# A change to a kernel

A Trainium2 kernel in Tile for eight cores. Each change is traced through the code before it is run; then its result is given, and at the end why.

## The inputs

From the reference program:

~~~python
kernel_name = 'mk_flamingo_gated_d1_seqx_r2_437b8b'
~~~

The reference program's inputs, by name, type and shape, before any split over the cores:

~~~text
x: bfloat16 [8, 1024, 512]
ctx_768: bfloat16 [8, 1024, 384]
g_xattn: bfloat16 [1]
g_ffn: bfloat16 [1]
L0_xattn_Wq: bfloat16 [512, 512]
L0_xattn_Wk: bfloat16 [384, 512]
L0_xattn_Wv: bfloat16 [384, 512]
L0_xattn_Wo: bfloat16 [512, 512]
L0_xattn_bo: bfloat16 [512]
L0_ffn_Wq: bfloat16 [512, 512]
L0_ffn_bq: bfloat16 [512]
L0_ffn_Wk: bfloat16 [512, 512]
L0_ffn_bk: bfloat16 [512]
L0_ffn_Wv: bfloat16 [512, 512]
L0_ffn_bv: bfloat16 [512]
L0_ffn_Wp: bfloat16 [512, 512]
L0_ffn_bp: bfloat16 [512]
L0_ffn_Wr: bfloat16 [15, 512]
L0_ffn_br: bfloat16 [15]
L0_ffn_Ws: bfloat16 [2, 512]
L0_ffn_bs: bfloat16 [2]
L0_ffn_temperature: bfloat16 [16, 1, 1]
L0_ffn_query_embedding: bfloat16 [16, 1, 32]
~~~

## The kernel

This version passes the check below.

~~~python
from concourse import bass, mybir
from concourse.masks import make_identity
BF = mybir.dt.bfloat16
F32 = mybir.dt.float32
I32 = mybir.dt.int32
AF = mybir.ActivationFunctionType
ALU = mybir.AluOpType
AX = mybir.AxisListType
GROUPS = [list(range(8))]
LN_EPS = 1e-5
F_SHIFT = -28.0
R_LO = 1e-30
R_HI = 1e25
def input_shard_spec():
    allc = ("core_a", "core_b", "hbm")
    return {"x": (allc, None, None), "ctx_768": (allc, None, None)}
def exact_path(tc, ins, out):
    nc = tc.nc
    V, S, T, G, SP = nc.vector, nc.scalar, nc.tensor, nc.gpsimd, nc.sync
    gd = nc.dram_tensor("gath_exact", [8, 128, 4096], BF)
    def bcast(ap, p=128):
        return ap.unsqueeze(0).to_broadcast([p] + list(ap.shape))
    with tc.sbuf_pool(name="ec", bufs=1) as ec, tc.sbuf_pool(name="ew", bufs=2) as ew, \
            tc.psum_pool(name="es", bufs=2) as es, tc.psum_pool(name="et", bufs=1) as et, \
            tc.psum_pool(name="em", bufs=2) as em:
        def load(nm, shape, src, tag=None):
            t = ec.tile(shape, BF, name=nm, tag=tag or nm)
            SP.dma_start(out=t[:], in_=src)
            return t
        def load_w(nm, a):
            return load("e_" + nm, [128, a, 512], ins[nm][:, :].rearrange("(a p) o -> p a o", p=128), tag=f"wl{a}")
        def load_b(nm, ap, n):
            return load("e_" + nm, [128, n], bcast(ap))
        x_sb = load("e_x", [128, 8, 512], ins["x"][0].rearrange("(t p) d -> p t d", p=128))
        c_sb = load("e_c", [128, 8, 384], ins["ctx_768"][0].rearrange("(t p) d -> p t d", p=128))
        ident = ec.tile([128, 128], BF, name="e_id")
        make_identity(nc, ident[:])
        nhalf = ec.tile([128, 16], F32, name="e_nh")
        V.memset(nhalf[:], -0.5)
        g2 = ec.tile([128, 2], BF, name="e_g2")
        SP.dma_start(out=g2[:, 0:1], in_=bcast(ins["g_xattn"][:]))
        SP.dma_start(out=g2[:, 1:2], in_=bcast(ins["g_ffn"][:]))
        tg = ec.tile([128, 2], F32, name="e_tg")
        S.activation(tg[:], g2[:], AF.Exp, scale=2.0)
        V.tensor_scalar(tg[:], tg[:], 1.0, None, op0=ALU.add)
        V.reciprocal(tg[:], tg[:])
        V.tensor_scalar(tg[:], tg[:], -2.0, 1.0, op0=ALU.mult, op1=ALU.add)
        tm = load_b("L0_ffn_temperature", ins["L0_ffn_temperature"][:, 0, 0], 16)
        sp = ec.tile([128, 16], F32, name="e_sp")
        V.scalar_tensor_tensor(sp[:], tm[:], -1.0, tm[:], op0=ALU.mult, op1=ALU.min)
        S.activation(sp[:], sp[:], AF.Exp)
        S.activation(sp[:], sp[:], AF.Ln, bias=1.0)
        V.scalar_tensor_tensor(sp[:], tm[:], 0.0, sp[:], op0=ALU.max, op1=ALU.add)
        V.tensor_scalar(sp[:], sp[:], 32.0 ** -0.5, None, op0=ALU.mult)
        def tpose(dst, srcs, p=128):
            pt = et.tile([128, 8, 128], BF, name="e_tp")
            for i, s in enumerate(srcs):
                T.transpose(pt[:, i, 0:p], s, ident[0:p, 0:p])
            V.tensor_copy(dst, pt[:, 0:len(srcs), 0:p])
        def rows_T(dst, src, n):
            for t in range(8):
                tpose(dst[:, :, t * 128:(t + 1) * 128], [src[:, t, i * 128:(i + 1) * 128] for i in range(n)])
        def norm_T(dst, src):
            for t in range(8):
                st = ew.tile([128, 6], F32, name="e_st")
                mv = ew.tile([128, 2], F32, name="e_mv")
                V.bn_stats(st[:], src[:, t, :])
                V.bn_aggr(mv[:], st[:])
                rs = ew.tile([128, 1], F32, name="e_rs")
                G.tensor_scalar(rs[:], mv[:, 1:2], 1.0, LN_EPS, op0=ALU.mult, op1=ALU.add)
                G.tensor_tensor(rs[:], rs[:], nhalf[:, 0:1], op=ALU.pow)
                xn = ew.tile([128, 512], BF, name="e_xn")
                V.tensor_scalar(xn[:], src[:, t, :], mv[:, 0:1], rs[:], op0=ALU.subtract, op1=ALU.mult)
                tpose(dst[:, :, t * 128:(t + 1) * 128], [xn[:, i * 128:(i + 1) * 128] for i in range(4)])
        def cols(dst, w, n, src):
            for ct in range(4):
                for c in range(2):
                    p = em.tile([128, 512], F32, name="e_pj")
                    for i in range(n):
                        T.matmul(p[:], w[:, i, ct * 128:(ct + 1) * 128], src[:, i, c * 512:(c + 1) * 512],
                                 start=i == 0, stop=i == n - 1)
                    V.tensor_copy(dst[:, ct, c * 512:(c + 1) * 512], p[:])
        def rows(src, w, n, evac):
            for t in range(8):
                p = em.tile([128, 512], F32, name="e_pj")
                for i in range(n):
                    T.matmul(p[:], src[:, i, t * 128:(t + 1) * 128], w[:, i, :], start=i == 0, stop=i == n - 1)
                evac(t, p)
        def attend(dst, qT, kT, v, nh, hd, scale):
            for t in range(8):
                for h in range(nh):
                    r0, ct = (h * hd) % 128, (h * hd) // 128
                    s = es.tile([128, 1024], F32, name="e_s")
                    for c in range(2):
                        T.matmul(s[:, c * 512:(c + 1) * 512], qT[r0:r0 + hd, ct, t * 128:(t + 1) * 128],
                                 kT[r0:r0 + hd, ct, c * 512:(c + 1) * 512], start=True, stop=True)
                    nb = ew.tile([128, 1], F32, name="e_nb")
                    V.tensor_reduce(nb[:], s[:], axis=AX.X, op=ALU.max)
                    V.tensor_scalar(nb[:], nb[:], -scale, None, op0=ALU.mult)
                    p = ew.tile([128, 1024], BF, name="e_p")
                    sm = ew.tile([128, 1], F32, name="e_sm")
                    S.activation(p[:], s[:], AF.Exp, bias=nb[:], scale=scale, accum_out=sm[:])
                    V.reciprocal(sm[:], sm[:])
                    pT = ew.tile([128, 8, 128], BF, name="e_pT")
                    tpose(pT[:], [p[:, k * 128:(k + 1) * 128] for k in range(8)])
                    o = em.tile([128, 512], F32, name="e_pj")
                    for k in range(8):
                        T.matmul(o[:, 0:hd], pT[:, k, :], v[:, k, h * hd:(h + 1) * hd], start=k == 0, stop=k == 7)
                    V.tensor_scalar(dst[:, t, h * hd:(h + 1) * hd], o[:, 0:hd], sm[:], None, op0=ALU.mult)
        cT = ec.tile([128, 3, 1024], BF, name="e_cT")
        xT = ec.tile([128, 4, 1024], BF, name="e_xT")
        qT = ec.tile([128, 4, 1024], BF, name="e_qT")
        kT = ec.tile([128, 4, 1024], BF, name="e_kT")
        v = ec.tile([128, 8, 512], BF, name="e_v")
        o = ec.tile([128, 8, 512], BF, name="e_o")
        x2 = ec.tile([128, 8, 512], F32, name="e_x2")
        rows_T(cT, c_sb, 3)
        norm_T(xT, x_sb)
        cols(qT, load_w("L0_xattn_Wq", 4), 4, xT)
        cols(kT, load_w("L0_xattn_Wk", 3), 3, cT)
        rows(cT, load_w("L0_xattn_Wv", 3), 3, lambda t, p: V.tensor_copy(v[:, t, :], p[:]))
        attend(o, qT, kT, v, 8, 64, 64 ** -0.5)
        rows_T(xT, o, 4)
        bo = load_b("L0_xattn_bo", ins["L0_xattn_bo"][:], 512)
        def add_x(t, p):
            V.tensor_tensor(x2[:, t, :], p[:], bo[:], op=ALU.add)
            V.scalar_tensor_tensor(x2[:, t, :], x2[:, t, :], tg[:, 0:1], x_sb[:, t, :], op0=ALU.mult, op1=ALU.add)
        rows(xT, load_w("L0_xattn_Wo", 4), 4, add_x)
        norm_T(xT, x2)
        def load_wT(nm):
            w = load_w(nm, 4)
            wT = ec.tile([128, 4, 512], BF, name="e_wT", tag="wT")
            for it in range(4):
                tpose(wT[:, it, :].rearrange("p (a o) -> p a o", a=4), [w[:, a, it * 128:(it + 1) * 128] for a in range(4)])
            return wT
        bias = {n: load_b(f"L0_ffn_{n}", ins[f"L0_ffn_{n}"][:], 512) for n in ("bq", "bk", "bv", "bp")}
        qe = load_b("L0_ffn_query_embedding", ins["L0_ffn_query_embedding"][:, 0, :].flatten(), 512)
        def heads(ap):
            return ap.rearrange("p (h d) -> p h d", d=32)
        def q_row(t, p):
            q = ew.tile([128, 512], F32, name="e_q")
            V.tensor_tensor(q[:], p[:], bias["bq"][:], op=ALU.add)
            sq = ew.tile([128, 512], F32, name="e_sq")
            V.tensor_tensor(sq[:], q[:], q[:], op=ALU.mult)
            n = ew.tile([128, 16], F32, name="e_n")
            V.tensor_reduce(n[:], heads(sq[:]), axis=AX.X, op=ALU.add)
            G.tensor_tensor(n[:], n[:], nhalf[:], op=ALU.pow)
            V.tensor_tensor(heads(q[:]), heads(q[:]), n[:].unsqueeze(2).to_broadcast([128, 16, 32]), op=ALU.mult)
            V.tensor_tensor(o[:, t, :], q[:], qe[:], op=ALU.add)
        rows(xT, load_wT("L0_ffn_Wq"), 4, q_row)
        rows_T(qT, o, 4)
        def k_row(t, p):
            q = ew.tile([128, 512], F32, name="e_q")
            V.tensor_tensor(q[:], p[:], bias["bk"][:], op=ALU.add)
            V.tensor_tensor(heads(o[:, t, :]), heads(q[:]), sp[:].unsqueeze(2).to_broadcast([128, 16, 32]), op=ALU.mult)
        rows(xT, load_wT("L0_ffn_Wk"), 4, k_row)
        rows_T(kT, o, 4)
        rows(xT, load_wT("L0_ffn_Wv"), 4, lambda t, p: V.tensor_tensor(v[:, t, :], p[:], bias["bv"][:], op=ALU.add))
        attend(o, qT, kT, v, 16, 32, 1.0)
        rows_T(xT, o, 4)
        wrs = ec.tile([17, 512], BF, name="e_wrs")
        SP.dma_start(out=wrs[0:15, :], in_=ins["L0_ffn_Wr"][:, :])
        SP.dma_start(out=wrs[15:17, :], in_=ins["L0_ffn_Ws"][:, :])
        brs = ec.tile([128, 17], BF, name="e_brs")
        SP.dma_start(out=brs[:, 0:15], in_=bcast(ins["L0_ffn_br"][:]))
        SP.dma_start(out=brs[:, 15:17], in_=bcast(ins["L0_ffn_bs"][:]))
        wrsT = ec.tile([128, 4, 17], BF, name="e_wrsT")
        tpose(wrsT[:], [wrs[:, i * 128:(i + 1) * 128] for i in range(4)], 17)
        g = ec.tile([128, 8], F32, name="e_g")
        def gate(t, p):
            l = ew.tile([128, 17], F32, name="e_l")
            V.tensor_tensor(l[:], p[:, 0:17], brs[:], op=ALU.add)
            m8 = ew.tile([128, 8], F32, name="e_m8")
            V.max(m8[:], l[:, 0:15])
            m2 = ew.tile([128, 1], F32, name="e_m2")
            V.tensor_reduce(m2[:], l[:, 15:17], axis=AX.X, op=ALU.max)
            e = ew.tile([128, 20], F32, name="e_e")
            V.tensor_scalar(e[:, 0:15], l[:, 0:15], m8[:, 0:1], None, op0=ALU.subtract)
            V.tensor_scalar(e[:, 15:18], m8[:, 0:3], m8[:, 0:1], None, op0=ALU.subtract)
            V.tensor_scalar(e[:, 18:20], l[:, 15:17], m2[:], None, op0=ALU.subtract)
            S.activation(e[:], e[:], AF.Exp)
            sm = ew.tile([128, 3], F32, name="e_s3")
            V.tensor_reduce(sm[:, 0:1], e[:, 0:15], axis=AX.X, op=ALU.add)
            V.tensor_reduce(sm[:, 1:2], e[:, 18:20], axis=AX.X, op=ALU.add)
            V.tensor_reduce(sm[:, 2:3], e[:, 15:18], axis=AX.X, op=ALU.add)
            V.reciprocal(sm[:, 0:2], sm[:, 0:2])
            sw = ew.tile([128, 2], F32, name="e_sw")
            V.tensor_scalar(sw[:], e[:, 18:20], sm[:, 1:2], None, op0=ALU.mult)
            a = ew.tile([128, 2], F32, name="e_a")
            V.tensor_tensor(a[:, 0:1], sm[:, 2:3], sm[:, 0:1], op=ALU.mult)
            V.scalar_tensor_tensor(a[:, 0:1], a[:, 0:1], 3.0, sw[:, 1:2], op0=ALU.mult, op1=ALU.mult)
            V.tensor_reduce(a[:, 1:2], sw[:], axis=AX.X, op=ALU.add)
            V.scalar_tensor_tensor(a[:, 0:1], a[:, 1:2], sw[:, 0:1], a[:, 0:1], op0=ALU.mult, op1=ALU.add)
            V.tensor_scalar(g[:, t:t + 1], a[:, 0:1], 2.0, None, op0=ALU.mult)
        for t in range(8):
            p = em.tile([128, 512], F32, name="e_pj")
            for i in range(4):
                T.matmul(p[:, 0:17], xT[:, i, t * 128:(t + 1) * 128], wrsT[:, i, :], start=i == 0, stop=i == 3)
            gate(t, p)
        def fin(t, p):
            q = ew.tile([128, 512], F32, name="e_q")
            V.scalar_tensor_tensor(q[:], p[:], g[:, t:t + 1], bias["bp"][:], op0=ALU.mult, op1=ALU.add)
            V.scalar_tensor_tensor(o[:, t, :], q[:], tg[:, 1:2], x2[:, t, :], op0=ALU.mult, op1=ALU.add)
        rows(xT, load_wT("L0_ffn_Wp"), 4, fin)
        with tc.collective(replica_groups=GROUPS, shared_outs=[gd[:, :, :]], sems=1) as cc:
            (recv,) = cc.sems
            inc = cc.remote_dma_broadcast_einops(gd[:, :, :], o[:].rearrange("p t c -> p (t c)"),
                                                 remote_sem=recv, repeat="R p f -> S R p f")
            cc.wait_inc(recv, inc, acquire=[gd[:, :, :]])
        for r in range(8):
            SP.dma_start(out=out[r, :, :].rearrange("(t p) d -> p t d", p=128),
                         in_=gd[r, :, :].rearrange("p (t d) -> p t d", d=512))
def kernel(tc, ins, outs):
    nc = tc.nc
    out = outs[0]
    with tc.sbuf_pool(name="fl", bufs=1) as fl:
        bad = main_path(tc, ins, out, fl)
    with tc.If(bad != 0):
        exact_path(tc, ins, out)
def main_path(tc, ins, out, fl):
    nc = tc.nc
    V, S, T, G, SP = nc.vector, nc.scalar, nc.tensor, nc.gpsimd, nc.sync
    x_d = ins["x"][0]
    c_d = ins["ctx_768"][0]
    from contextlib import ExitStack
    with ExitStack() as es:
        cst = es.enter_context(tc.sbuf_pool(name="cst", bufs=1))
        wk = es.enter_context(tc.sbuf_pool(name="wk", bufs=2))
        pp = es.enter_context(tc.sbuf_pool(name="pp", bufs=14))
        ps = es.enter_context(tc.psum_pool(name="ps", bufs=1))
        ring = {"s": [0, 2], "av": [6], "mm": [7, 5, 4]}
        turn = {"s": 0, "av": 0, "mm": 0}
        def bank(kind, shape, dt):
            r = ring[kind]
            b = r[turn[kind] % len(r)]
            turn[kind] += 1
            n = "x".join(str(v) for v in shape[1:]) + ("b" if dt == BF else "")
            nm = f"{kind}{b}_{n}"
            return ps.tile(shape, dt, name=nm, tag=nm, offset=b * 2048)
        x_sb = cst.tile([128, 8, 512], BF, name="x_sb", tag="G0")
        x2 = cst.tile([128, 8, 512], F32, name="x2")
        cT = cst.tile([128, 3, 1024], BF, name="cT", tag="Y")
        xnT = cst.tile([128, 8, 4, 128], BF, name="xnT", tag="G1")
        wq = cst.tile([128, 4, 512], BF, name="wq", tag="B")
        wkk = cst.tile([128, 3, 512], BF, name="wkk")
        wv = cst.tile([128, 3, 512], BF, name="wv")
        wo = cst.tile([128, 4, 512], BF, name="wo")
        qT = cst.tile([128, 4, 1024], BF, name="qT", tag="G2")
        kT = cst.tile([128, 4, 1024], BF, name="kT", tag="G3")
        vx = cst.tile([128, 8, 8, 66], BF, name="vx")
        fkT = cst.tile([128, 4, 1024], BF, name="fkT")
        vf = cst.tile([128, 8, 16, 34], BF, name="vf")
        wT = [cst.tile([128, 4, 512], BF, name=f"wT{i}") for i in range(4)]
        wrsT = cst.tile([128, 4, 17], BF, name="wrsT")
        wrs = cst.tile([17, 512], BF, name="wrs")
        ident = cst.tile([128, 128], BF, name="ident")
        ones = cst.tile([128, 128], BF, name="ones")
        bo_b = cst.tile([128, 512], BF, name="bo_b")
        bq_b = cst.tile([128, 512], BF, name="bq_b")
        bv_b = cst.tile([128, 512], BF, name="bv_b")
        bp_b = cst.tile([128, 512], BF, name="bp_b")
        qe_b = cst.tile([128, 512], BF, name="qe_b")
        brs_b = cst.tile([128, 17], BF, name="brs_b")
        bk_c = cst.tile([128, 4], BF, name="bk_c")
        bk_f = cst.tile([128, 4], F32, name="bk_f")
        tm_r = cst.tile([128, 16], BF, name="tm_r")
        spk = cst.tile([128, 4], F32, name="spk")
        sp1 = cst.tile([128, 16], F32, name="sp1")
        bps = cst.tile([128, 512], F32, name="bps")
        bos = cst.tile([128, 512], F32, name="bos")
        g2 = cst.tile([128, 2], BF, name="g2")
        tg = cst.tile([128, 2], F32, name="tg")
        eps = cst.tile([128, 1], F32, name="eps")
        rr = cst.tile([128, 192], F32, name="rr")
        rx = rr[:, 0:64].rearrange("p (c a q h) -> p c a q h", c=4, a=4, q=2)
        rf = rr[:, 64:192].rearrange("p (c a q h) -> p c a q h", c=4, a=4, q=2)
        def bcast(ap, p=128):
            return ap.unsqueeze(0).to_broadcast([p] + list(ap.shape))
        SP.dma_start(out=x_sb[:, 0, :], in_=x_d[0:128, :])
        S.dma_start(out=x_sb[:, 1, :], in_=x_d[128:256, :])
        G.dma_start(out=tm_r[:], in_=bcast(ins["L0_ffn_temperature"][:, 0, 0]))
        G.dma_start(out=g2[:, 0:1], in_=bcast(ins["g_xattn"][:]))
        G.dma_start(out=g2[:, 1:2], in_=bcast(ins["g_ffn"][:]))
        wk_d = ins["L0_xattn_Wk"][:, :].rearrange("(a p) o -> p a o", p=128)
        wq_d = ins["L0_xattn_Wq"][:, :].rearrange("(a p) o -> p a o", p=128)
        S.dma_start(out=wkk[:, :, 0:128], in_=wk_d[:, :, 0:128])
        S.dma_start(out=wq[:, :, 0:128], in_=wq_d[:, :, 0:128])
        for lo, hi in ((0, 256), (256, 512), (512, 1024)):
            SP.dma_start_transpose(out=cT[:, :, lo:hi], in_=c_d[lo:hi, :])
        S.dma_start(out=wkk[:, :, 128:512], in_=wk_d[:, :, 128:512])
        S.dma_start(out=wq[:, :, 128:512], in_=wq_d[:, :, 128:512])
        SP.dma_start(out=wv[:], in_=ins["L0_xattn_Wv"][:, :].rearrange("(a p) o -> p a o", p=128))
        SP.dma_start(out=x_sb[:, 2:4, :], in_=x_d[256:512, :].rearrange("(t p) c -> p t c", p=128))
        SP.dma_start(out=x_sb[:, 4:8, :], in_=x_d[512:1024, :].rearrange("(t p) c -> p t c", p=128))
        for i, nm in ((0, "Wk"), (2, "Wq"), (1, "Wv"), (3, "Wp")):
            SP.dma_start_transpose(out=wT[i][:], in_=ins["L0_ffn_" + nm][:, :])
        SP.dma_start(out=wo[:], in_=ins["L0_xattn_Wo"][:, :].rearrange("(a p) o -> p a o", p=128))
        SP.dma_start(out=bo_b[:], in_=bcast(ins["L0_xattn_bo"][:]))
        with nc.allow_non_contiguous_dma(reason="tiny per-partition parameters"):
            SP.dma_start(out=bk_c[:], in_=ins["L0_ffn_bk"][:].rearrange("(t p) -> p t", p=128))
        SP.dma_start(out=bp_b[:], in_=bcast(ins["L0_ffn_bp"][:]))
        SP.dma_start(out=bq_b[:], in_=bcast(ins["L0_ffn_bq"][:]))
        SP.dma_start(out=qe_b[:], in_=bcast(ins["L0_ffn_query_embedding"][:, 0, :].flatten()))
        SP.dma_start(out=bv_b[:], in_=bcast(ins["L0_ffn_bv"][:]))
        SP.dma_start(out=wrs[0:15, :], in_=ins["L0_ffn_Wr"][:, :])
        SP.dma_start(out=wrs[15:17, :], in_=ins["L0_ffn_Ws"][:, :])
        SP.dma_start(out=brs_b[:, 0:15], in_=bcast(ins["L0_ffn_br"][:]))
        SP.dma_start(out=brs_b[:, 15:17], in_=bcast(ins["L0_ffn_bs"][:]))
        make_identity(nc, ident[:])
        V.memset(eps[:], LN_EPS)
        V.memset(ones[:], 1.0)
        junk = wk.tile([128, 512], BF, name="junk", tag="osf")
        V.memset(junk[:], 0.0)
        G.memset(vx[:, :, :, 64:65], 1.0)
        G.memset(vf[:, :, :, 32:33], 1.0)
        def transpose(dst, srcs, eng=None):
            n = len(srcs)
            p = bank("mm", [128, 8, 128], BF)
            for i, v in enumerate(srcs):
                T.transpose(p[:, i, :], v, ident[:])
            src = p[:, 0:n, :]
            if len(dst.shape) == 4:
                src = src.rearrange("p (a b) c -> p a b c", a=dst.shape[1])
            (S.copy if eng is S else V.tensor_copy)(dst, src)
        xn = {}
        def ln_a(src, c, i, key):
            if i == 0:
                xn[(key, c)] = (wk.tile([128, 2, 2], F32, name="mv", bufs=4), wk.tile([128, 2], F32, name="rs", bufs=4))
            mv, rs = xn[(key, c)]
            st = wk.tile([128, 6], F32, name="st", bufs=4)
            V.bn_stats(st[:], src[:, 2 * c + i, :])
            V.bn_aggr(mv[:, i, :], st[:])
        def ln_rs(c, key):
            mv, rs = xn[(key, c)]
            S.activation(rs[:], mv[:, :, 1], AF.Ln, bias=eps[:])
            S.activation(rs[:], rs[:], AF.Exp, scale=-0.5)
        def ln_b(src, c, key):
            mv, rs = xn.pop((key, c))
            v = xn[(key, c)] = wk.tile([128, 2, 512], BF, name="xn")
            for i in range(2):
                V.tensor_scalar(v[:, i, :], src[:, 2 * c + i, :], mv[:, i, 0:1], rs[:, i:i + 1], op0=ALU.subtract,
                                op1=ALU.mult)
        def crossbar(dst, src, c):
            SP.dma_start_transpose(out=dst[:, 2 * c:2 * c + 2].rearrange("p i k q -> p (i k) q"),
                                   in_=src[:].rearrange("p i c -> p (i c)"))
        def x_lna(c):
            ln_a(x_sb, c, 0, "x")
            ln_a(x_sb, c, 1, "x")
        def x_lnb(c):
            ln_b(x_sb, c, "x")
        def x_lnc(c):
            crossbar(xnT, xn.pop(("x", c)), c)
        def x_lnc0(i, eng=None):
            transpose(xnT[:, i], [xn[("x", 0)][:, i, k * 128:(k + 1) * 128] for k in range(4)], eng)
        def x_res(t):
            G.tensor_tensor(x2[:, t, :], x_sb[:, t, :], bos[:], op=ALU.add)
        def x_q(ct0, n, c, eng=None):
            p = bank("mm", [128, 2, 256], F32)
            for j in range(n):
                ct = ct0 + j
                for i in range(4):
                    T.matmul(p[:, j, :].rearrange("p (a b) -> p a b", a=2), wq[:, i, ct * 128:(ct + 1) * 128],
                             xnT[:, 2 * c:2 * c + 2, i, :],
                             start=i == 0, stop=i == 3, skip_group_check=True)
            (S.copy if eng is S else V.tensor_copy)(qT[:, ct0:ct0 + n, c * 256:(c + 1) * 256], p[:, 0:n, :])
        def x_k(ct, c, eng=None):
            p = bank("mm", [128, 512], F32)
            for i in range(3):
                T.matmul(p[:], wkk[:, i, ct * 128:(ct + 1) * 128], cT[:, i, c * 512:(c + 1) * 512],
                         start=i == 0, stop=i == 2)
            (S.copy if eng is S else V.tensor_copy)(kT[:, ct, c * 512:(c + 1) * 512], p[:])
        def x_k2(ct, c, eng=None):
            p = bank("mm", [128, 256], F32)
            for i in range(3):
                T.matmul(p[:], wkk[:, i, ct * 128:(ct + 1) * 128], cT[:, i, c * 256:(c + 1) * 256],
                         start=i == 0, stop=i == 2)
            (S.copy if eng is S else V.tensor_copy)(kT[:, ct, c * 256:(c + 1) * 256], p[:])
        def x_v(t, eng=None):
            p = bank("mm", [128, 512], F32)
            for i in range(3):
                T.matmul(p[:], cT[:, i, t * 128:(t + 1) * 128], wv[:, i, :], start=i == 0, stop=i == 2)
            (S.copy if eng is S else V.tensor_copy)(vx[:, t, :, 0:64], p[:].rearrange("p (h d) -> p h d", d=64))
        def wrs_transpose():
            p = bank("mm", [128, 4, 18], BF)
            for i in range(4):
                T.transpose(p[:, i, 0:17], wrs[:, i * 128:(i + 1) * 128], ident[0:17, 0:17])
            V.tensor_copy(wrsT[:], p[:, :, 0:17])
        P = {}
        acc = {}
        row0 = [0, 256, 512, 768, 896]
        ntile = [2, 2, 2, 1, 1]
        osb = {}
        late = {}
        def x_s(c, pr, kp):
            s = bank("s", [128, 2, 2, 256], F32)
            for k in range(2):
                for j in range(2):
                    kt = 2 * kp + k
                    T.matmul(s[:, j, k, :], kT[64 * j:64 * j + 64, pr, kt * 128:(kt + 1) * 128],
                             qT[64 * j:64 * j + 64, pr, c * 256:(c + 1) * 256],
                             start=True, stop=True, skip_group_check=True)
            p = pp.tile([128, 2, 2, 256], BF, name="p", tag="p")
            S.activation(p[:], s[:], AF.Exp, scale=64 ** -0.5)
            P[("x", c, pr, kp)] = p
        def x_av(c, pr, kp):
            p = P.pop(("x", c, pr, kp))
            if kp == 0:
                acc["x"] = bank("av", [128, 2, 2, 65], F32)
                if pr == 0:
                    osb[("x", c)] = wk.tile([128, 2, 512], BF, name="osx")
            a = acc["x"]
            for k in range(2):
                for j in range(2):
                    for q in range(2):
                        T.matmul(a[:, q, j, :], p[:, j, k, q * 128:(q + 1) * 128], vx[:, 2 * kp + k, 2 * pr + j, 0:65],
                                 start=kp == 0 and k == 0 and j == 0 and q == 0, stop=kp == 3 and k == 1,
                                 skip_group_check=True)
            if kp == 3:
                r = rx[:, c, pr]
                V.reciprocal(r, a[:, :, :, 64])
                V.tensor_tensor(osb[("x", c)][:, :, pr * 128:(pr + 1) * 128].rearrange("p q (h d) -> p q h d", d=64),
                                a[:, :, :, 0:64], r.unsqueeze(3).to_broadcast([128, 2, 2, 64]), op=ALU.mult)
        def f_s(c, Q, kp, us):
            n = ntile[c]
            nk = 4 // n
            ss = {u: bank("s", [128, 2, nk, n * 128], F32) for u in us}
            for k in range(nk):
                for u in us:
                    for h in range(2):
                        j, kt = 2 * u + h, nk * kp + k
                        T.matmul(ss[u][:, h, k, :].rearrange("p (a b) -> p a b", a=n),
                                 fkT[32 * j:32 * j + 32, Q, kt * 128:(kt + 1) * 128],
                                 late["fqT"][32 * j:32 * j + 32, row0[c] // 128:row0[c] // 128 + n, Q, :],
                                 start=True, stop=True, skip_group_check=True, tile_position=(32 * j, 0))
            for u in us:
                p = pp.tile([128, 2, nk, n * 128], BF, name="p", tag="p")
                S.activation(p[:], ss[u][:], AF.Exp, bias=F_SHIFT)
                P[("f", c, Q, kp, u)] = p
        def f_av(c, Q, kp, u):
            split = c < 2
            n = ntile[c]
            nk = 4 // n
            end = kp == 8 // nk - 1
            p = P.pop(("f", c, Q, kp, u))
            first, last = split or kp == 0, split or end
            if first and u == 0:
                acc["f"] = bank("av", [128, n, 4, 33], F32)
                if Q == 0 and kp == 0:
                    osb[("f", c)] = wk.tile([128, n, 512], BF, name=f"osf{n}", tag="osf")
                    if c == 0:
                        late["part"] = cst.tile([128, 2, 4, 264], F32, name="part")
            a = acc["f"]
            for k in range(nk):
                for j in range(2):
                    for q in range(n):
                        T.matmul(a[:, q, 2 * u + j, :], p[:, j, k, q * 128:(q + 1) * 128],
                                 vf[:, nk * kp + k, 4 * Q + 2 * u + j, 0:33],
                                 start=first and u == 0 and k == 0 and j == 0 and q == 0,
                                 stop=last and k == nk - 1, skip_group_check=True)
            if last and u == 1:
                src = a[:]
                if split:
                    pv = late["part"][:, c, Q].rearrange("p (q h d) -> p q h d", q=2, h=4)
                    if kp == 0:
                        V.tensor_copy(pv, a[:])
                    else:
                        V.tensor_tensor(pv, pv, a[:], op=ALU.add)
                    src = pv
                if end:
                    r = rf[:, c, Q] if c < 3 else rf[:, 3, Q, c - 3:c - 2]
                    V.reciprocal(r, src[:, :, :, 32])
                    V.tensor_tensor(osb[("f", c)][:, :, Q * 128:(Q + 1) * 128].rearrange("p q (h d) -> p q h d", d=32),
                                    src[:, :, :, 0:32], r.unsqueeze(3).to_broadcast([128, n, 4, 32]), op=ALU.mult)
        oT = {}
        def xp1(c, eng=None):
            o = osb[("x", c)]
            oT[c] = wk.tile([128, 2, 4, 128], BF, name="oT")
            crossbar(oT[c], o, 0)
        def xp2(t):
            p = bank("mm", [128, 512], F32)
            o = oT[t // 2]
            for i in range(4):
                T.matmul(p[:], o[:, t % 2, i, :], wo[:, i, :], start=i == 0, stop=i == 3)
            V.scalar_tensor_tensor(x2[:, t, :], p[:], tg[:, 0:1], x2[:, t, :], op0=ALU.mult, op1=ALU.add)
            ln_a(x2, t // 2, t % 2, "y")
        def y_lnb(c):
            ln_b(x2, c, "y")
        def xp3(c, eng=None):
            if c == 0:
                late["ynT"] = cst.tile([128, 8, 4, 128], BF, name="ynT", tag="Y")
            crossbar(late["ynT"], xn.pop(("y", c)), c)
        def x_bp(t):
            G.tensor_tensor(x2[:, t, :], x2[:, t, :], bps[:], op=ALU.add)
        def f_k(cp, c):
            p = bank("mm", [128, 2, 256], F32)
            for j in range(2):
                ct = 2 * cp + j
                for i in range(4):
                    T.matmul(p[:, j, :].rearrange("p (a b) -> p a b", a=2), wT[0][:, i, ct * 128:(ct + 1) * 128],
                             late["ynT"][:, 2 * c:2 * c + 2, i, :],
                             start=i == 0, stop=i == 3, skip_group_check=True)
            for j in range(2):
                ct = 2 * cp + j
                V.tensor_scalar(fkT[:, ct, c * 256:(c + 1) * 256], p[:, j, :], bk_f[:, ct:ct + 1], spk[:, ct:ct + 1],
                                op0=ALU.add, op1=ALU.mult)
        def f_v(t):
            p = bank("mm", [128, 512], F32)
            for i in range(4):
                T.matmul(p[:], late["ynT"][:, t, i, :], wT[1][:, i, :], start=i == 0, stop=i == 3)
            V.tensor_tensor(vf[:, t, :, 0:32], p[:].rearrange("p (h d) -> p h d", d=32),
                            bv_b[:].rearrange("p (h d) -> p h d", d=32), op=ALU.add)
        qrow = {}
        def f_q1(t):
            c, i = t // 2, t % 2
            if i == 0:
                qrow[c] = [wk.tile([128, 2, 512], F32, name="qr", bufs=1), wk.tile([128, 32], F32, name="qs")]
            qr, qs = qrow[c]
            p = bank("mm", [128, 512], F32)
            for k in range(4):
                T.matmul(p[:], late["ynT"][:, t, k, :], wT[2][:, k, :], start=k == 0, stop=k == 3)
            V.tensor_tensor(qr[:, i, :], p[:], bq_b[:], op=ALU.add)
            sq = wk.tile([128, 512], F32, name="sq", bufs=3)
            G.tensor_tensor(sq[:], qr[:, i, :], qr[:, i, :], op=ALU.mult)
            qrow[(c, i, "sq")] = sq
        def f_q1b(t):
            c, i = t // 2, t % 2
            qs, sq = qrow[c][1], qrow.pop((c, i, "sq"))
            V.tensor_reduce(qs[:, i * 16:(i + 1) * 16], sq[:].rearrange("p (h d) -> p h d", d=32), axis=AX.X, op=ALU.add)
        def f_qrs(c):
            qs = qrow[c][1]
            S.activation(qs[:], qs[:], AF.Ln)
            S.activation(qs[:], qs[:], AF.Exp, scale=-0.5)
        def f_q2(c):
            qr, y = qrow[c]
            qb = qrow[(c, "qb")] = wk.tile([128, 2, 512], BF, name="qb")
            for i in range(2):
                E = V if i == 1 else G
                m = wk.tile([128, 512], F32, name="sq", bufs=3)
                E.tensor_tensor(m[:].rearrange("p (h d) -> p h d", d=32), qr[:, i, :].rearrange("p (h d) -> p h d", d=32),
                                y[:, i * 16:(i + 1) * 16].unsqueeze(2).to_broadcast([128, 16, 32]), op=ALU.mult)
                E.tensor_tensor(qb[:, i, :], m[:], qe_b[:], op=ALU.add)
        def f_q3(c, eng=None):
            qb = qrow.pop((c, "qb"))
            if c == 0:
                late["fqT"] = cst.tile([128, 8, 4, 128], BF, name="fqT")
            crossbar(late["fqT"], qb, c)
        hT = {}
        def fp0(c, Q, n):
            if Q == 0:
                hT[c] = wk.tile([128, ntile[c], 4, 128], BF, name=f"hT{ntile[c]}", tag="hT")
            transpose(hT[c][:, :, Q:Q + n, :],
                      [osb[("f", c)][:, i, (Q + k) * 128:(Q + k + 1) * 128] for i in range(ntile[c]) for k in range(n)])
        gt = {}
        def fp1(c):
            n = ntile[c]
            lg = bank("mm", [128, 2, 17], F32)[:, 0:n]
            for i in range(n):
                for k in range(4):
                    T.matmul(lg[:, i, :], hT[c][:, i, k, :], wrsT[:, k, :], start=i == 0 and k == 0, stop=k == 3,
                             skip_group_check=True)
            ls = wk.tile([128, 2, 17], F32, name="ls")[:, 0:n]
            V.tensor_tensor(ls, lg, brs_b[:].unsqueeze(1).to_broadcast([128, n, 17]), op=ALU.add)
            e = wk.tile([128, 2, 20], F32, name="e")[:, 0:n]
            m8 = wk.tile([128, 2, 8], F32, name="m8")[:, 0:n]
            m2 = wk.tile([128, 2], F32, name="m2")[:, 0:n]
            for i in range(n):
                V.max(m8[:, i, :], ls[:, i, 0:15])
            V.tensor_tensor(m2, ls[:, :, 15], ls[:, :, 16], op=ALU.max)
            V.tensor_tensor(e[:, :, 0:15], ls[:, :, 0:15], m8[:, :, 0:1].to_broadcast([128, n, 15]), op=ALU.subtract)
            V.tensor_tensor(e[:, :, 15:18], m8[:, :, 0:3], m8[:, :, 0:1].to_broadcast([128, n, 3]), op=ALU.subtract)
            V.tensor_tensor(e[:, :, 18:20], ls[:, :, 15:17], m2.unsqueeze(2).to_broadcast([128, n, 2]), op=ALU.subtract)
            gt[c] = e
        def fp1e(c):
            S.activation(gt[c], gt[c], AF.Exp)
        def fp2(c):
            n = ntile[c]
            e = gt[c]
            sm = wk.tile([128, 2, 3], F32, name="sm")[:, 0:n]
            V.tensor_reduce(sm[:, :, 0], e[:, :, 0:15], axis=AX.X, op=ALU.add)
            V.tensor_reduce(sm[:, :, 1], e[:, :, 18:20], axis=AX.X, op=ALU.add)
            V.tensor_reduce(sm[:, :, 2], e[:, :, 15:18], axis=AX.X, op=ALU.add)
            rc = wk.tile([128, 2, 2], F32, name="rc")[:, 0:n]
            V.reciprocal(rc, sm[:, :, 0:2])
            sw = wk.tile([128, 2, 2], F32, name="sw")[:, 0:n]
            g = wk.tile([128, 2], F32, name="g")[:, 0:n]
            gs = wk.tile([128, 2], F32, name="gs")[:, 0:n]
            E = V
            E.tensor_tensor(g, sm[:, :, 2], rc[:, :, 0], op=ALU.mult)
            E.tensor_tensor(sw, e[:, :, 18:20], rc[:, :, 1:2].to_broadcast([128, n, 2]), op=ALU.mult)
            E.tensor_scalar(g, g, 3.0, None, op0=ALU.mult)
            E.tensor_tensor(gs, sw[:, :, 0], sw[:, :, 1], op=ALU.add)
            E.tensor_tensor(g, g, sw[:, :, 1], op=ALU.mult)
            E.tensor_tensor(gs, gs, sw[:, :, 0], op=ALU.mult)
            E.tensor_tensor(g, g, gs, op=ALU.add)
            E.tensor_scalar(g, g, 2.0, tg[:, 1:2], op0=ALU.mult, op1=ALU.mult)
            gt[c] = g
            gt[("res", c)] = wk.tile([128, n, 512], BF, name=f"res{n}", tag="res")
        wp = {}
        def fp3(c, i, ks=range(4)):
            if 0 in ks:
                wp[c] = bank("mm", [128, 512], F32)
            p = wp[c]
            for k in ks:
                T.matmul(p[:], hT[c][:, i, k, :], wT[3][:, k, :], start=k == 0, stop=k == 3)
            if 3 not in ks:
                return
            V.scalar_tensor_tensor(gt[("res", c)][:, i, :], p[:], gt[c][:, i:i + 1], x2[:, row0[c] // 128 + i, :],
                                   op0=ALU.mult, op1=ALU.add)
        def send(c, i):
            t = row0[c] // 128 + i
            gd = cst.tile([128, 8, 512], BF, name=f"gd{t}", tag=f"G{t % 4}")
            with tc.collective(replica_groups=GROUPS, shared_outs=[gd[:]], sems=1) as cc:
                (recv,) = cc.sems
                inc = cc.remote_dma_broadcast_einops(gd[:], gt[("res", c)][:, i, :], remote_sem=recv,
                                                     repeat="R p f -> S p R f")
                cc.wait_inc(recv, inc, acquire=[gd[:]])
            SP.dma_start(out=out[:, t * 128:(t + 1) * 128, :].rearrange("r p d -> p r d"), in_=gd[:])
        cnt = fl.tile([128, 3], F32, name="cnt")
        cntb = fl.tile([128, 1], BF, name="cntb")
        okm = fl.tile([128, 192], BF, name="okm")
        flag = fl.tile([128, 1], I32, name="flag")
        flags = fl.tile([128, 8, 1], I32, name="flags")
        fsum = fl.tile([128, 1], I32, name="fsum")
        def in_range(lo, hi, k):
            V.tensor_scalar(okm[:, lo:hi], rr[:, lo:hi], R_LO, None, op0=ALU.is_ge)
            V.scalar_tensor_tensor(okm[:, lo:hi], rr[:, lo:hi], R_HI, okm[:, lo:hi], op0=ALU.is_le, op1=ALU.mult)
            V.tensor_reduce(cnt[:, k:k + 1], okm[:, lo:hi], axis=AX.X, op=ALU.add)
        def share_flag():
            V.tensor_tensor(cntb[:], cnt[:, 0:1], cnt[:, 1:2], op=ALU.add)
            p = bank("mm", [128, 1], F32)
            T.matmul(p[:], ones[:], cntb[:], start=True, stop=True)
            V.tensor_scalar(flag[:], p[:], float(128 * 192) - 0.5, None, op0=ALU.is_lt)
            with tc.collective(replica_groups=GROUPS, shared_outs=[flags[:]], sems=1) as cc:
                (recv,) = cc.sems
                inc = cc.remote_dma_broadcast_einops(flags[:], flag[:], remote_sem=recv, repeat="R p f -> S p R f")
                cc.wait_inc(recv, inc, acquire=[flags[:]])
        def params():
            V.scalar_tensor_tensor(sp1[:], tm_r[:], -1.0, tm_r[:], op0=ALU.mult, op1=ALU.min)
            S.activation(sp1[:], sp1[:], AF.Exp)
            S.activation(sp1[:], sp1[:], AF.Ln, bias=1.0)
            S.activation(tg[:], g2[:], AF.Exp, scale=2.0)
        def params2():
            V.scalar_tensor_tensor(sp1[:], tm_r[:], 0.0, sp1[:], op0=ALU.max, op1=ALU.add)
            for g in range(4):
                V.tensor_scalar(spk[32 * g:32 * g + 32, :],
                                sp1[32 * g:32 * g + 32, :].rearrange("p (t g) -> p t g", g=4)[:, :, g],
                                32.0 ** -0.5, None, op0=ALU.mult)
            V.tensor_copy(bk_f[:], bk_c[:])
        def params3():
            V.tensor_scalar(tg[:], tg[:], 1.0, None, op0=ALU.add)
            V.reciprocal(tg[:], tg[:])
            V.tensor_scalar(tg[:], tg[:], -2.0, 1.0, op0=ALU.mult, op1=ALU.add)
        def scaled_biases():
            V.tensor_scalar(bos[:], bo_b[:], tg[:, 0:1], None, op0=ALU.mult)
            V.tensor_scalar(bps[:], bp_b[:], tg[:, 1:2], None, op0=ALU.mult)
        xs = [(c, pr, kp) for c in range(4) for pr in range(4) for kp in range(4)]
        fu = [(c, Q, kp, u) for c, kps in ((0, (0,)), (0, (1,)), (1, (0,)), (1, (1,)))
              for kp in kps for Q in range(4) for u in range(2)]
        units = [("x",) + v for v in xs[:40]]
        for i in range(6):
            units += [("x",) + v for v in xs[40 + 4 * i:44 + 4 * i]] + [("f",) + v for v in fu[4 * i:4 * i + 4]]
        units += [("f",) + v for v in fu[24:]]
        pairs = [units[i:i + 2] for i in range(0, 96, 2)]
        NA, NB = 16, 48
        quads = [(c, Q, kp) for kp in (2, 3) for c in range(2) for Q in range(4)]
        quads += [(c, Q, kp) for c in (2,) for Q in range(4) for kp in range(4)]
        quads += [(c, Q, kp) for c in (3, 4) for Q in range(4) for kp in range(2)]
        pairs += [[("f",) + v + (u,) for u in range(2)] for v in quads]
        bg = {}
        pre = {}
        def at(i, *tasks):
            bg.setdefault(i, []).extend(tasks)
        at(0, (x_q, 1, 1, 0, S), (x_k2, 0, 2), (x_k2, 0, 3), (x_k, 1, 0, S))
        at(1, (x_k, 1, 1, S), (x_lna, 1), (x_v, 0), (x_q, 2, 2, 0), (x_v, 1))
        at(2, (x_k, 2, 0, S), (ln_rs, 1, "x"), (x_v, 2, S), (x_k, 2, 1), (x_v, 3))
        at(3, (x_v, 4, S), (x_k, 3, 0), (x_lnb, 1), (x_lnc, 1), (x_v, 5), (x_lna, 2))
        at(4, (x_k, 3, 1, S), (ln_rs, 2, "x"), (x_v, 6), (x_v, 7), (params2,), (params3,))
        at(5, (x_lnb, 2), (x_lnc, 2), (x_lna, 3), (scaled_biases,))
        at(6, (x_q, 0, 2, 1), (ln_rs, 3, "x")); at(7, (x_lnb, 3), (x_lnc, 3))
        at(9, (x_q, 2, 2, 1)); at(13, (x_q, 0, 2, 2)); at(17, (x_q, 2, 2, 2))
        at(22, (x_q, 0, 2, 3)); at(31, (x_q, 2, 2, 3))
        for t in range(8):
            at(6 + t // 2, (x_res, t))
        at(44, (wrs_transpose,))
        def post_x(c, rs, *b):
            (pre if rs >= NA else bg).setdefault(rs, []).append((ln_rs, c, "y"))
            for n, task in zip(b, ((xp1, c), (xp2, 2 * c), (xp2, 2 * c + 1), (y_lnb, c), (xp3, c), (f_k, 0, c), (f_k, 1, c),
                                   (f_v, 2 * c), (f_v, 2 * c + 1), (x_bp, 2 * c), (x_bp, 2 * c + 1))):
                at(n, task)
        def q_tasks(c, rs, *b):
            pre.setdefault(rs, []).append((f_qrs, c))
            for n, task in zip(b, ((f_q1, 2 * c), (f_q1, 2 * c + 1), (f_q1b, 2 * c), (f_q1b, 2 * c + 1), (f_q2, c), (f_q3, c))):
                at(n, task)
        post_x(0, 11, 8, 10, 10, 12, 12, 14, 16, 20, 21, 22, 23)
        q_tasks(0, 16, 14, 14, 15, 15, 17, 17)
        post_x(1, 20, 16, 18, 19, 21, 21, 23, 24, 25, 26, 36, 37)
        q_tasks(1, 30, 27, 28, 28, 29, 31, 31)
        post_x(2, 31, 26, 29, 30, 32, 32, 34, 35, 36, 37, 43, 44)
        q_tasks(2, 41, 38, 39, 39, 40, 42, 42)
        post_x(3, 46, 42, 44, 45, 47, 47, 49, 50, 51, 52, 64, 65)
        q_tasks(3, 56, 53, 54, 54, 55, 57, 57)
        C = NB
        def post_f(c, *b):
            for n, task in zip(b, ((fp0, c, 0, 2), (fp0, c, 2, 2), (fp1, c), (fp1e, c), (fp2, c), (fp3, c, 0), (send, c, 0),
                                   (fp3, c, 1), (send, c, 1))):
                at(C + n, task)
        post_f(0, 12, 14, 17, 17, 19, 21, 21, 22, 22)
        post_f(1, 16, 18, 20, 20, 22, 25, 25, 26, 26)
        post_f(2, 27, 34, 35, 35, 37, 39, 39, 40, 40)
        post_f(3, 38, 41, 42, 42, 43, 44, 44)
        at(C + 41, (in_range, 0, 160, 0)); at(C + 47, (fp0, 4, 0, 3))
        EP = mybir.EngineType
        with tc.manual_schedule(engines={EP.PE, EP.Activation, EP.DVE, EP.Pool}):
            warm = bank("av", [128, 512], F32)
            def keep_warm(n):
                for _ in range(n):
                    T.matmul(warm[:], ones[:], junk[:], start=True, stop=True)
            keep_warm(7)
            S.preload_act_table_set("natural_log_exp_and_others")
            x_lna(0)
            ln_rs(0, "x")
            x_lnb(0)
            params()
            x_k2(0, 0)
            keep_warm(1)
            x_lnc0(0)
            x_lnc0(1)
            keep_warm(2)
            x_q(0, 1, 0)
            keep_warm(2)
            x_s(*pairs[0][0][1:])
            x_k2(0, 1)
            x_s(*pairs[0][1][1:])
            def score(pair):
                if pair[0][0] == "x":
                    for un in pair:
                        x_s(*un[1:])
                else:
                    f_s(*pair[0][1:4], (0, 1))
            pend = []
            def do_avs(n):
                for _ in range(n):
                    un = pend.pop(0)
                    (x_av if un[0] == "x" else f_av)(*un[1:])
            for i, pair in enumerate(pairs):
                pend += pair
                tasks = bg.get(i, [])
                if i < NA:
                    if i >= 5:
                        do_avs(min(4, len(pend) - 2))
                    for fn, *a in tasks:
                        fn(*a)
                    if i == NA - 1:
                        ring.update(s=[0, 2, 4], mm=[7])
                        turn["s"] = 0
                    score(pairs[i + 1])
                    continue
                for fn, *a in pre.get(i, []):
                    fn(*a)
                if i + 1 < len(pairs):
                    score(pairs[i + 1])
                for fn, *a in tasks[:1]:
                    fn(*a)
                do_avs(len(pend) - 2)
                for fn, *a in tasks[1:]:
                    fn(*a)
            ring.update(mm=[7, 0, 1, 2, 3])
            fp3(4, 0, (0, 1, 2))
            do_avs(2)
            fp0(4, 3, 1)
            fp1(4)
            fp1e(4)
            in_range(160, 192, 1)
            share_flag()
            fp2(4)
            fp3(4, 0, (3,))
            V.tensor_reduce(fsum[:], flags[:, :, 0], axis=AX.X, op=ALU.max)
            send(4, 0)
        bad = nc.values_load(fsum[0:1, 0:1], min_val=0, max_val=1)
    return bad
~~~

## The check

Each version is built for the chip and then run in the instruction-level simulator with its race detector on. The run must end, and the outputs must be finite and agree with the reference within bounds. A version can fail by a data race, a semaphore race, a deadlock, NaN or inf, wrong values, a read of memory that it has not written, or a refusal by the build. The simulator fills memory that was never written with NaN and refuses most reads of bytes that still belong to an earlier tile. Tile gives a tile its slot at its first write; tiles of one tag take their slots in the order in which the code first writes them, while other ready work may be reordered; a deadlock over slots is found when the kernel is built.

## Change 1, to the kernel above

~~~diff
--- before.py
+++ after.py
@@ -226,7 +226,7 @@
     with ExitStack() as es:
         cst = es.enter_context(tc.sbuf_pool(name="cst", bufs=1))
         wk = es.enter_context(tc.sbuf_pool(name="wk", bufs=2))
-        pp = es.enter_context(tc.sbuf_pool(name="pp", bufs=14))
+        pp = es.enter_context(tc.sbuf_pool(name="pp", bufs=12))
         ps = es.enter_context(tc.psum_pool(name="ps", bufs=1))
         ring = {"s": [0, 2], "av": [6], "mm": [7, 5, 4]}
         turn = {"s": 0, "av": 0, "mm": 0}
@@ -436,19 +436,24 @@
                 p = pp.tile([128, 2, nk, n * 128], BF, name="p", tag="p")
                 S.activation(p[:], ss[u][:], AF.Exp, bias=F_SHIFT)
                 P[("f", c, Q, kp, u)] = p
+        visits = {(c, Q): [[0, 1]] for c in (3, 4) for Q in range(4)}
+        for Q in range(4):
+            visits[(0, Q)] = [[0], [1], [2], [3]]
+            visits[(1, Q)] = [[0, 1], [2], [3]]
+            visits[(2, Q)] = ([[0, 1, 2], [3]], [[0, 1, 2], [3]], [[0, 1], [2, 3]], [[0, 1, 2, 3]])[Q]
         def f_av(c, Q, kp, u):
-            split = c < 2
             n = ntile[c]
             nk = 4 // n
-            end = kp == 8 // nk - 1
+            vs = visits[(c, Q)]
+            vi = [kp in v for v in vs].index(True)
+            first, last, end = kp == vs[vi][0], kp == vs[vi][-1], vi == len(vs) - 1
             p = P.pop(("f", c, Q, kp, u))
-            first, last = split or kp == 0, split or end
             if first and u == 0:
                 acc["f"] = bank("av", [128, n, 4, 33], F32)
-                if Q == 0 and kp == 0:
+                if ("f", c) not in osb:
                     osb[("f", c)] = wk.tile([128, n, 512], BF, name=f"osf{n}", tag="osf")
                     if c == 0:
-                        late["part"] = cst.tile([128, 2, 4, 264], F32, name="part")
+                        late["part"] = cst.tile([128, 11, 264], F32, name="part")
             a = acc["f"]
             for k in range(nk):
                 for j in range(2):
@@ -459,9 +464,9 @@
                                  stop=last and k == nk - 1, skip_group_check=True)
             if last and u == 1:
                 src = a[:]
-                if split:
-                    pv = late["part"][:, c, Q].rearrange("p (q h d) -> p q h d", q=2, h=4)
-                    if kp == 0:
+                if len(vs) > 1:
+                    pv = late["part"][:, 4 * c + Q].rearrange("p (q h d) -> p q h d", q=2, h=4)
+                    if vi == 0:
                         V.tensor_copy(pv, a[:])
                     else:
                         V.tensor_tensor(pv, pv, a[:], op=ALU.add)
@@ -654,18 +659,18 @@
             V.tensor_scalar(bos[:], bo_b[:], tg[:, 0:1], None, op0=ALU.mult)
             V.tensor_scalar(bps[:], bp_b[:], tg[:, 1:2], None, op0=ALU.mult)
         xs = [(c, pr, kp) for c in range(4) for pr in range(4) for kp in range(4)]
-        fu = [(c, Q, kp, u) for c, kps in ((0, (0,)), (0, (1,)), (1, (0,)), (1, (1,)))
-              for kp in kps for Q in range(4) for u in range(2)]
-        units = [("x",) + v for v in xs[:40]]
-        for i in range(6):
-            units += [("x",) + v for v in xs[40 + 4 * i:44 + 4 * i]] + [("f",) + v for v in fu[4 * i:4 * i + 4]]
-        units += [("f",) + v for v in fu[24:]]
-        pairs = [units[i:i + 2] for i in range(0, 96, 2)]
+        fq = [(0, Q, 0) for Q in range(4)] + [(0, Q, 1) for Q in range(4)] + [(1, Q, kp) for Q in range(4) for kp in (0, 1)]
+        fq += [(c, Q, 2) for c in (0, 1) for Q in range(4)] + [(2, Q, kp) for Q in (0, 1) for kp in (0, 1, 2)]
+        fq += [(2, 2, 0), (2, 2, 1)] + [(c, Q, 3) for c in (0, 1) for Q in range(4)] + [(2, 0, 3), (2, 1, 3), (2, 2, 2), (2, 2, 3)]
+        fq += [(2, 3, kp) for kp in range(4)] + [(c, Q, kp) for c in (3, 4) for Q in range(4) for kp in range(2)]
+        xp = [[("x",) + v for v in xs[i:i + 2]] for i in range(0, 64, 2)]
+        fp = [[("f",) + v + (u,) for u in range(2)] for v in fq]
+        pairs, xp, fp = xp[:20] + fp[:2] + xp[20:22] + fp[2:4] + xp[22:24], xp[24:], fp[4:]
+        for i in range(4):
+            pairs += fp[:4] + xp[:2]
+            xp, fp = xp[2:], fp[4:]
+        pairs += fp
         NA, NB = 16, 48
-        quads = [(c, Q, kp) for kp in (2, 3) for c in range(2) for Q in range(4)]
-        quads += [(c, Q, kp) for c in (2,) for Q in range(4) for kp in range(4)]
-        quads += [(c, Q, kp) for c in (3, 4) for Q in range(4) for kp in range(2)]
-        pairs += [[("f",) + v + (u,) for u in range(2)] for v in quads]
         bg = {}
         pre = {}
         def at(i, *tasks):
@@ -678,7 +683,7 @@
         at(5, (x_lnb, 2), (x_lnc, 2), (x_lna, 3), (scaled_biases,))
         at(6, (x_q, 0, 2, 1), (ln_rs, 3, "x")); at(7, (x_lnb, 3), (x_lnc, 3))
         at(9, (x_q, 2, 2, 1)); at(13, (x_q, 0, 2, 2)); at(17, (x_q, 2, 2, 2))
-        at(22, (x_q, 0, 2, 3)); at(31, (x_q, 2, 2, 3))
+        at(29, (x_q, 0, 2, 3)); at(40, (x_q, 2, 2, 3))
         for t in range(8):
             at(6 + t // 2, (x_res, t))
         at(44, (wrs_transpose,))
@@ -691,22 +696,22 @@
             pre.setdefault(rs, []).append((f_qrs, c))
             for n, task in zip(b, ((f_q1, 2 * c), (f_q1, 2 * c + 1), (f_q1b, 2 * c), (f_q1b, 2 * c + 1), (f_q2, c), (f_q3, c))):
                 at(n, task)
-        post_x(0, 11, 8, 10, 10, 12, 12, 14, 16, 20, 21, 22, 23)
+        post_x(0, 11, 8, 10, 10, 12, 12, 14, 18, 19, 20, 22, 24)
         q_tasks(0, 16, 14, 14, 15, 15, 17, 17)
-        post_x(1, 20, 16, 18, 19, 21, 21, 23, 24, 25, 26, 36, 37)
-        q_tasks(1, 30, 27, 28, 28, 29, 31, 31)
-        post_x(2, 31, 26, 29, 30, 32, 32, 34, 35, 36, 37, 43, 44)
-        q_tasks(2, 41, 38, 39, 39, 40, 42, 42)
-        post_x(3, 46, 42, 44, 45, 47, 47, 49, 50, 51, 52, 64, 65)
-        q_tasks(3, 56, 53, 54, 54, 55, 57, 57)
+        post_x(1, 20, 16, 18, 19, 21, 21, 25, 26, 27, 28, 32, 34)
+        q_tasks(1, 26, 23, 24, 24, 25, 27, 27)
+        post_x(2, 32, 28, 30, 31, 33, 33, 35, 36, 37, 39, 47, 49)
+        q_tasks(2, 45, 42, 43, 43, 44, 46, 46)
+        post_x(3, 56, 52, 54, 55, 57, 57, 59, 60, 61, 62, 70, 72)
+        q_tasks(3, 66, 63, 64, 64, 65, 67, 67)
         C = NB
         def post_f(c, *b):
             for n, task in zip(b, ((fp0, c, 0, 2), (fp0, c, 2, 2), (fp1, c), (fp1e, c), (fp2, c), (fp3, c, 0), (send, c, 0),
                                    (fp3, c, 1), (send, c, 1))):
                 at(C + n, task)
-        post_f(0, 12, 14, 17, 17, 19, 21, 21, 22, 22)
-        post_f(1, 16, 18, 20, 20, 22, 25, 25, 26, 26)
-        post_f(2, 27, 34, 35, 35, 37, 39, 39, 40, 40)
+        post_f(0, 19, 21, 22, 22, 24, 25, 25, 26, 26)
+        post_f(1, 23, 25, 26, 26, 28, 29, 29, 30, 30)
+        post_f(2, 27, 33, 34, 34, 36, 37, 37, 38, 38)
         post_f(3, 38, 41, 42, 42, 43, 44, 44)
         at(C + 41, (in_range, 0, 160, 0)); at(C + 47, (fp0, 4, 0, 3))
         EP = mybir.EngineType
@@ -759,10 +764,13 @@
                     fn(*a)
                 if i + 1 < len(pairs):
                     score(pairs[i + 1])
+                tasks = sorted(tasks, key=lambda t: t[0] not in (x_q, xp2, f_k, f_v, f_q1, fp0, fp1, fp3))
                 for fn, *a in tasks[:1]:
+                    if fn is xp1:
+                        break
                     fn(*a)
                 do_avs(len(pend) - 2)
-                for fn, *a in tasks[1:]:
+                for fn, *a in tasks[tasks[:1] != [] and tasks[0][0] is not xp1:]:
                     fn(*a)
             ring.update(mm=[7, 0, 1, 2, 3])
             fp3(4, 0, (0, 1, 2))
~~~

### Trace

1. The diff in order.
 - `pp` goes from 14 to 12 buffers.
 - A new `visits` table replaces `split` in `f_av`. It decides `first`, `last` and `end`, and so the spans of the "av" accumulator in bank 6.
 - `part` becomes `[128, 11, 264]`, indexed `4 * c + Q`.
 - The order of `pairs` is rebuilt from `fq`, `xp` and `fp`.
 - Two `x_q` calls move, to 29 and 40.
 - All `post_x` rows and `q_tasks` rows 1 to 3 change, and `post_f` rows 0 to 2.
 - From step 16 on, tasks are sorted with PE work first, and a leading `xp1` runs after `do_avs`.

2. Space. A `p` tile is 2·2·256·2 = 2048 B per partition, so `pp` shrinks by 4096 B. `part` grows from 8·264·4 = 8448 B to 11·264·4 = 11616 B, which is 3168 B more. The net is a drop.

3. Are 12 `p` slots enough under a fixed engine order? Pair 0 is scored before the loop, and steps 0 to 4 score pairs 1 to 5 with no AV work, which gives 12 live tiles. Step 5 calls `do_avs(min(4, len(pend) - 2))` = 4 before `score(pairs[6])`, so the thirteenth tile finds a slot whose readers were issued earlier. From step 16, `score` precedes `do_avs`, with pairs i-1, i and i+1 live: 6 tiles. The fit is exact and closes.

4. Pair numbering. `fq` has 16+8+6+2+8+4+4+16 = 64 entries and `xp` has 32, so 96 pairs remain. Positions:
 - x pairs for c2 are 16–19, 22, 23, 26, 27; for c3 they are 32, 33, 38, 39, 44, 45, 50, 51.
 - (0,Q,0) is 20, 21, 24, 25; (0,Q,1) is 28–31.
 - (1,Q,0/1) is 34–37 and 40–43; (0,Q,2) is 46–49; (1,Q,2) is 52–55.
 - (2,0,0..2) is 56–58, (2,1,0..2) is 59–61, (2,2,0/1) is 62, 63.
 - (0,Q,3) is 64–67, (1,Q,3) is 68–71, (2,0,3) and (2,1,3) are 72, 73, (2,2,2/3) is 74, 75, (2,3,·) is 76–79.
 - c3 is 80–87 and c4 is 88–95.

 From pair 17 on, pair i is scored at step i-1, before that step's `bg` tasks, and its AV runs at step i+1.

5. Is bank 6 shared by two open accumulations? (1,0,0) and (1,0,1) sit at 34, 35, and the other c1 couples at 36–37, 40–41, 42–43 are adjacent too. The c2 visits are 56–58, 59–61, 62–63, 72, 73, 74–75 and 76–79, each unbroken. Each x `pr` needs two pairs (kp 0,1 then 2,3), for example 22–23 and 32–33, also adjacent. Only the first matmul of a visit has `start` true. The Trainium skill's PSUM page says such a matmul clears the bits of the whole bank in its quadrants, and later writes onto clear bits overwrite, so u=1's columns begin clean. No visit is cut.

6. `part` indexing. c0 uses 0–3, c1 uses 4–7, and c2 with Q 0 to 2 uses 8–10. (2,3) has one visit, so `len(vs) > 1` is false and index 11 is never formed. `V.tensor_copy(pv, a[:])` runs at `vi == 0`, so each slice is written before it is added to. `part` is created at the first AV, (0,0,0), where c == 0. In bounds and written.

7. Are scores traced before their operands?
 - First f score: pair 20 at step 19. `f_k(0,0)` is at 14 and `f_q3(0)` at 17. Q=2 is scored at 23, after `f_k(1,0)` at 18. Its AV at 21 follows `f_v` at 19 and 20.
 - kp=1: scored at 27, after `f_k` at 25 and 26; AV at 29, after `f_v` at 27 and 28.
 - c=1 queries: scored at 33, `f_q3(1)` at 27.
 - kp=2: scored at 45, `f_k` at 35, 36, `f_v` at 37, 39. c=2 queries: scored at 55, `f_q3(2)` at 46.
 - kp=3: scored at 63, `f_k` at 59, 60; AV at 65, `f_v` at 61, 62.
 - c=3 and 4 queries: scored from 79, `f_q3(3)` at 67.
 - x c3: pr 0 scored at 31 after `x_q` at 29; pr 2 scored at 43 after `x_q` at 40.

 All are written first.

8. The preparation chains. `xp1(1)` at 16 leads its list, so the `break` defers it past the AV of pair 15, which completes `osx`. `xp1(2)` at 28 sorts behind `f_v(3)` and follows the AV of pair 27. `xp1(3)` at 52 follows the AV of pair 51. `ln_rs` at 20, 32, 56 follows the second `xp2` at 19, 31, 55. `f_qrs` at 26, 45, 66 follows the last `f_q1b` at 25, 44, 65. `x_bp` always follows its `y_lnb` (32 after 21, 47 after 33, 70 after 57).

9. Could the sort invert a dependency inside one step? Step 27 holds `f_v(2)`, `f_q2(1)`, `f_q3(1)`: order kept. Step 64 puts `f_q1(7)` before `f_q1b(6)`, whose source came at 63. Step 67 moves `fp0(0,0,2)` ahead; it reads Q 0 and 1, finished at 65 and 66. Step 74 becomes `fp3(0,1)`, `fp1(1)`, `send`, `fp1e(1)`, and the send still follows its `fp3`. Step 86 becomes `fp3(2,1)`, `fp0(3)`, `send`. With empty tasks the slice index is False, that is 0. The sort is stable and nothing inverts.

10. Slot cycles, a new tile written before an old one's last reader is issued:
 - `osf`, 2 buffers: c2's first write is at the end of (2,0), AV step 73; c0's last read is `fp0(0,2,2)` at 69. c3 writes at 82, c1 last read 73. c4 writes at 90, c2 last read 81.
 - `hT`: c2 at 75, c0's last `fp3` at 74, one step apart. c3 at 86 against 78; c4 at 95 against 86.
 - `res`: c2 at 85 against `send(0,1)` at 74. `g`: 84 against 74. `e`: 82 against 72.
 - `qr`, 1 buffer: 23 after 17, 42 after 27, 63 after 46.
 - `gd` on G1: send at 74, after `xnT`'s last use at 40. G2 at 77 and G3 at 78, after x scoring ended.

 No cycle forms.

11. Gate and tail inputs. `fp0(0,2,2)` at 69 needs Q 3 written at 68; `fp0(1,·)` at 71, 73 needs 70, 72; `fp0(2,·)` at 75, 81 needs 74, 80. `in_range(0, 160)` at 89 follows c2's last reciprocal at 80. The number of `mm` bank calls is unchanged, so the tail's five-bank ring still gives four different banks to the open `wp[4]` and the three following users.

12. Weighing. No read precedes its write, no tile waits on a later reader, and the partial sums cover each kp once for every (c, Q). The tightest new places are the 12 `p` tiles, closed by step 5's four AVs coming before its score, and c2's `hT` at 75, closed by `fp3(0,1)` at 74. The forecast is a pass.

Verdict before the run: it passes the check (chance of passing: 90 in 100).

### Result

The version passed the check.

## Why change 1 passed

A near version read memory that it had not written, or went out of bounds:

~~~text
concourse.bass_interp.WorkerFailure: Worker process crashed during simulation: 1 (exit code 1), 2 (exit code 1), 3 (exit code 1), 4 (exit code 1), 5 (exit code 1), 6 (exit code 1), 7 (exit code 1), 8 (exit code 1)
Worker 1 raised RuntimeError: Attempt to read data for sbuf tensor qs_939 (id: 111) accessed memory that's partially uninitialized
(The other workers' errors are in this exception's `raised`, and on stderr.)
~~~

From that version to this one:

~~~diff
--- before.py
+++ after.py
@@ -698,5 +698,5 @@
                 at(n, task)
         post_x(0, 11, 8, 10, 10, 12, 12, 14, 18, 19, 20, 22, 24)
-        q_tasks(0, 16, 14, 15, 15, 16, 17, 17)
+        q_tasks(0, 16, 14, 14, 15, 15, 17, 17)
         post_x(1, 20, 16, 18, 19, 21, 21, 25, 26, 27, 28, 32, 34)
         q_tasks(1, 26, 23, 24, 24, 25, 27, 27)
@@ -765,8 +765,11 @@
                 if i + 1 < len(pairs):
                     score(pairs[i + 1])
+                tasks = sorted(tasks, key=lambda t: t[0] not in (x_q, xp2, f_k, f_v, f_q1, fp0, fp1, fp3))
                 for fn, *a in tasks[:1]:
+                    if fn is xp1:
+                        break
                     fn(*a)
                 do_avs(len(pend) - 2)
-                for fn, *a in tasks[1:]:
+                for fn, *a in tasks[tasks[:1] != [] and tasks[0][0] is not xp1:]:
                     fn(*a)
             ring.update(mm=[7, 0, 1, 2, 3])
~~~

The place that broke in the near version is the first query chain, where `q_tasks` puts `f_qrs` into `pre` and the other tasks into `bg`. From `NA` = 16 on, the loop runs `for fn, *a in pre.get(i, [])` before that step's `bg` tasks. So both `f_q1b` calls must stand in an earlier step than `f_qrs`.

`f_qrs` runs `S.activation(qs[:], qs[:], AF.Ln)` over all 32 columns. Each `f_q1b(t)` writes only `qs[:, i * 16:(i + 1) * 16]`.

With `q_tasks(0, 16, 14, 14, 15, 15, 17, 17)`, `f_q1(0)` and `f_q1(1)` run at 14, both `f_q1b` at 15, and `f_qrs(0)` at the head of 16. All 32 columns are written.

The near version had `q_tasks(0, 16, 14, 15, 15, 16, 17, 17)`. There `f_q1b(1)` sits in `bg[16]`, behind `f_qrs(0)` in `pre[16]`, so columns 16 to 31 were unwritten when read. That fits "sbuf tensor qs_939" being "partially uninitialized". The message names the tensor but not the instruction. In the code, the `Ln` in `f_qrs(0)` is the only instruction that reads a `qs` before both halves are written. The other lines of the repair, the sort and the `xp1` break, only reorder `bg` tasks, among themselves or against `do_avs`, and these run after `pre` either way, so they do not bear on this read.

The deciding rule comes from the loop's code, and the check's ban on unwritten reads does the rest. The later chains keep the gap: last `f_q1b` at 25, 44 and 65, `f_qrs` at 26, 45 and 66.

The trace in hindsight. Recounting gives the same 96 pair positions, the 12-tile peak of `p`, the adjacent bank 6 visits and the 3168 B growth of `part`.

Step 8 holds the deciding argument, but only for three chains: "`f_qrs` at 26, 45, 66 follows the last `f_q1b` at 25, 44, 65". It leaves out chain 0, at 16 after 15, which is the one that failed in the near version. Step 9 shows that the sort inverts nothing inside one step's `bg` list; it does not take up `pre` against `bg`.

The pass settles, for the build and the simulator, the doubts over slot cycles and operand order. No run on a chip is shown.

To carry over. When rows of a hand-made schedule move, check for every chain, the first included, that each partial writer stands in an earlier step than a whole-tile reader in the list that the loop runs first.
